# A change to a kernel

A Trainium2 kernel in raw Bass. Each change is traced through the code before it is run; then its result is given, and at the end why.

## The inputs

From the reference program:

~~~python
kernel_name = 'mk_flamingo_gated_d1_seqx_r4_6e7309'
~~~

The reference program's inputs, by name, type and shape:

~~~text
x: float32 [4, 512, 512]
ctx_2048: float32 [4, 512, 512]
mask_BxSx4224_bf0: bool [4, 512, 1056]
g_xattn: float32 [1]
g_ffn: float32 [1]
L0_xattn_wq: float32 [512, 512]
L0_xattn_wk: float32 [512, 512]
L0_xattn_wv: float32 [512, 512]
L0_xattn_wo: float32 [512, 512]
L0_ffn_up_weight: float32 [2048, 512]
L0_ffn_down_weight: float32 [512, 2048]
L0_ffn_up_scale: float32 [2048]
L0_ffn_down_scale: float32 [512]
L0_ffn_output_scale: float32 [1]
~~~

## The kernel

This version passes the check below. Parts that the changes do not touch are left out, as marked.

~~~python
from contextlib import ExitStack
import concourse.bass as bass
from concourse import mybir
F32 = mybir.dt.float32
F32R = mybir.dt.float32r
ALU = mybir.AluOpType
ACT = mybir.ActivationFunctionType
AX = mybir.AxisListType
P = 128
HI, LO = 0, 1
PASSES = ((HI, HI), (HI, LO), (LO, HI))
def gated_block(nc, x, x_turned, ctx_kv, ctx_turned, g_xattn, g_ffn, wk, wq, wv, wo, ffn_w, up_scale, down_scale,
                output_scale, out):
    BATCH, ROWS, DIM = x.shape
    HC = ffn_w.shape[0]
    HG = HC // 2
    RT = ROWS // P
    DC = DIM // P
    KEYS = ctx_kv.shape[1] + ROWS
    KC = KEYS // P
    EPS = 1e-5
# ... lines 22 to 28 stand in the diff
    PROJS_ALL = PROJS_FIRST + PROJS_BATCH * (BATCH - 1) + 2 * 4
    SPLIT = {W_K: 0, W_Q: DC, W_V: 2 * DC, W_O: 3 * DC}
    def turn0(b):
        return RT + TURNS_BATCH * b
    def proj0(b):
        return PROJS_FIRST + PROJS_BATCH * b
    row_tiles = "(r p) d -> p r d"
    x_v = x.rearrange("b (r p) d -> b p r d", p=P)
    ctx_v = ctx_kv.rearrange("b (r p) d -> b p r d", p=P)
    x_turned_v = x_turned.rearrange("b (c p) k -> b p c k", p=P)
    ctx_turned_v = ctx_turned.rearrange("b (c p) k -> b p c k", p=P)
    out_v = out.rearrange("b (r p) d -> p (b r) d", p=P)
    with ExitStack() as stack:
# ... lines 42 to 45 left out
        def sem(name):
            return stack.enter_context(nc.semaphore(name))
        A11, A12, A21, A22, S1, S2, S3, S4 = range(8)
# ... lines 49 to 51 left out
        def at(name, kb, shape, dt=F32):
            return nc.alloc_sbuf_tensor_at(name, shape, dt, offset=base + kb * KB)
        rows = at("rows", 0, [P, BATCH * RT, DIM])
        weights = at("weights", 32, [P, 4, 2, DC, DIM], F32R)
        four_x = at("four_x", 96, [P, 4, 2, DC, ROWS], F32R)
# ... lines 57 to 59 left out
        probsT = at("probsT", 160, [P, 2, KC, ROWS], F32R)
        probs = at("probs", 192, [P, RT, KEYS])
        first_normed = at("first_normed", 200, [P, RT, DIM])
        raw_ctx = at("raw_ctx", 208, [P, RT, DIM])
        normed = at("normed", 208, [P, RT, DIM])
        turned_x = at("turned_x", 208, [P, DC, ROWS])
        raw_w = at("raw_w", 216, [P, 1024])
        raw_late = at("raw_late", 204, [P, 1024])
        all_facts = at("all_facts", 216, [P, 2, ROWS])
        raw_q = at("raw_q", 120, [P, DC, ROWS])
        raw_new = at("raw_new", 152, [P, DC, ROWS])
        raw_t = at("raw_t", 176, [P, KC, ROWS])
        s3_op = at("s3_op", 216, [P, 2, 2, 2 * P], F32R)
        HALF = (slice(0, 2 * P), slice(2 * P, 4 * P))
        TOP, BOTTOM = slice(0, 2), slice(2, 4)
# ... lines 75 to 78 left out
        def q_left(i, s):
            if i == S3:
                return s3_op[:, s]
            buf, chunks, cols = {A11: (qT, TOP, 0), A12: (qT, BOTTOM, 0), A22: (qT, BOTTOM, 1), S1: (qT, TOP, 1),
                                 S2: (new_side, TOP, 0), S4: (new_side, TOP, 1)}[i]
            return buf[:, s, chunks, HALF[cols]]
        def t_place(i):
            k = (T1, T2, T3, T4).index(i)
            return slice(2 * k, 2 * k + 2)
        def key_right(i, s):
            if i in (B11, B21):
                return ctx_side[:, s, TOP if i == B11 else BOTTOM, :]
            if i == B22:
                return new_side[:, s, BOTTOM, :]
            return probsT[:, s, t_place(i), :]
        HR = 4
        hid_split = at("hid_split", 32, [P, HR, 2, ROWS], F32R)
        down_signs = at("down_signs", 48, [P, HC, DIM], F32R)
        ops_a = at("ops_a", 80, [P, 4, 2, 2, ROWS], F32R)
        ops_b = at("ops_b", 160, [P, 3, 2, 2, ROWS], F32R)
        hid1_slots = at("hid1", 112, [P, HC, ROWS])
        up_ops = at("up_ops", 144, [P, 2, 8, 2 * P], F32R)
        sums = at("sums", 184, [P, 3, ROWS])
        p1_copy, p17, p16 = (sums[:, i, :] for i in range(3))
        hid0 = at("hid0", 192, [P, HR, ROWS])
# ... lines 104 to 113 stand in the diff
            return hid1_slots[:, (q + HG) % HC, :]
        def right(i):
            return ops_a[:, i] if i < 4 else ops_b[:, i - 4]
        out_gain = sb("out_gain", [P, DIM])
        ident = sb("ident", [P, P])
        hid_gain = sb("hid_gain", [P, HC])
        stats = sb("stats", [P, RT, 6])
        mean_var = sb("mean_var", [P, RT, 2])
        var_eps = sb("var_eps", [P, RT])
        minus_half = sb("minus_half", [P, RT])
        eps = sb("eps", [P, RT])
        mean_rstd = sb("mean_rstd", [P, 2, RT])
        rstd = mean_rstd[:, 1, :]
        block_rows = nc.dram_tensor("block_rows", (BATCH, DIM, ROWS), F32).ap()
        block_rows_v = block_rows.rearrange("b (c p) k -> b p c k", p=P)
        squares_v = block_rows.rearrange("b (j a) (r i n) -> b i a r j n", a=SQ, i=P // SQ, n=SQ)
        rows_away = nc.dram_tensor("rows_away", (P, 2 * RT, DIM), F32).ap()
        row_facts = nc.dram_tensor("row_facts", (BATCH - 1, 2, RT, P), F32).ap()
# ... lines 132 to 142 left out
        ones = at("ones", 176, [P, 2 * P], mybir.dt.bfloat16)
# ... lines 144 to 156 left out
        small_in, ctx_in, out_stored = map(sem, ("small_in", "ctx_in", "out_stored"))
        x0_in = [sem(f"x0_in{i}") for i in range(RT)]
        x_in = {b: sem(f"x_in{b}") for b in range(1, BATCH)}
        wk_in = [sem(f"wk_in{i}") for i in range(DC)]
        w_in = {w: sem(f"w_in{w}") for w in (W_Q, W_V, W_O)}
        signs_in, late_in = sem("signs_in"), sem("late_in")
        means_out, facts_stored, facts_in, turned_x_in = map(sem, (
            "means_out", "facts_stored", "facts_in", "turned_x_in"))
        centred, turned_normed, next_hi, next_lo = map(sem, ("centred", "turned_normed", "next_hi", "next_lo"))
        ident_zero, ident_ready, half_ready = map(sem, ("ident_zero", "ident_ready", "half_ready"))
        tanh_done, gain_done = sem("tanh_done"), sem("gain_done")
        w_hi = sem("w_hi")
        w_ready = {w: sem(f"w_ready{w}") for w in (W_K, W_Q, W_V, W_O)}
        first_rstd = sem("first_rstd")
        turned, turn_hi, turn_lo = map(sem, ("turned", "turn_hi", "turn_lo"))
        proj_done, proj_hi, proj_lo, raw_kq = map(sem, ("proj_done", "proj_hi", "proj_lo", "raw_kq"))
        t_sums, t_hi, t_ready, s_sums, s_hi, s_ready = map(sem, (
            "t_sums", "t_hi", "t_ready", "s_sums", "s_hi", "s_ready"))
        scored, score_p1, score_c11, score_sums, max_done, exp_done = map(sem, (
            "scored", "score_p1", "score_c11", "score_sums", "max_done", "exp_done"))
        ctx_hi, ctx_ready = sem("ctx_hi"), sem("ctx_ready")
        stats_done, meanvar_done, eps_done, rstd_done, normed_done = map(sem, (
            "stats_done", "meanvar_done", "eps_done", "rstd_done", "normed_done"))
        inv_done, rowgain_done = sem("inv_done"), sem("rowgain_done")
        wo_done, attended = sem("wo_done"), sem("attended")
        signs_ready, left_ready = sem("signs_ready"), sem("left_ready")
        rows_spilled, rows_back = sem("rows_spilled"), sem("rows_back")
# ... lines 184 to 189 stand in the diff
        x_sums, x_hi, x_ready = map(sem, ("x_sums", "x_hi", "x_ready"))
        up_done, p1_out, up_sums, relu_done = map(sem, ("up_done", "p1_out", "up_sums", "relu_done"))
        hid_hi, hid_ready = sem("hid_hi"), sem("hid_ready")
        down_done, acc_out, acc_scaled, out_ready = map(sem, ("down_done", "acc_out", "acc_scaled", "out_ready"))
        odd_scaled, pool_scaled, pool_out_ready = map(sem, ("odd_scaled", "pool_scaled", "pool_out_ready"))
        last_scaled = sem("last_scaled")
        ones_ready = sem("ones_ready")
        LAST = RT * (BATCH - 1)
        LAST_DOWNS = [(q, r) for r in (0, 1) for q in (HC - 4, HC - 3, HC - 2)] + [(HC - 1, 0), (HC - 1, 1)] + [
            (q, r) for r in (2, 3) for q in (HC - 4, HC - 3, HC - 2, HC - 1)]
        PAIR_END = [(HC - 2, 0), (HC - 2, 1), (HC - 1, 0), (HC - 1, 1), (HC - 2, 2), (HC - 1, 2), (HC - 2, 3), (HC - 1, 3)]
        def accumulated(c, r):
            if c % 2:
# ... lines 203 to 210 left out
            return q // 2 + HG * (q % 2)
        def last_down(r):
            return RT * (HC * BATCH - 4) + LAST_DOWNS.index((HC - 1, r)) + 1
        AT_P1, AT_P7, AT_P6, AT_P2, AT_P5, AT_P4, AT_P3 = range(7)
        AT_P17, AT_P16, AT_C22, AT_C21, AT_C12 = range(5)
        X_ORDER = (B11, B21, B22, T1, T3, T2, T4)
        SIGNS = [("down", 0), ("down", 4), ("down", 1), ("down", 5), ("up", 0), ("up", 1)]
        LATE_DOWN = (2, 6, 3, 7)
        for i, block_index in enumerate(LATE_DOWN):
            SIGNS += [("down", block_index), ("up", i + 2)]
        SIGNS += [("up", g) for g in range(2 + len(LATE_DOWN), 2 * HG)]
        OWN_PLACE = [SIGNS.index(("down", i)) for i in LATE_DOWN[1:]]
# ... lines 223 to 228 stand in the diff
            return 4 * pair + SUM_ORDER[pair].index(i) + 1
        def right_raw(pair, i):
            b_half = raw_x[pair]
            b11, b21, b12, b22 = b_half[:, 0, 0:2, :], b_half[:, 0, 2:4, :], b_half[:, 1, 0:2, :], b_half[:, 1, 2:4, :]
            if pair == 0:
                return {B11: b11, B21: b21, B22: b22, T1: b11, T3: b12, T2: b22, T4: b21}[i]
            return {B11: b11, B21: b21, B22: b22, T1: b12, T3: normed[:, 0:2, :], T2: normed[:, 2:4, :], T4: b21}[i]
        def product_done(g, k):
            return 7 * g + k + 1
        def sum_done(g, k):
            return 5 * g + k + 1
        def x_at(pair, i):
            return 7 * pair + X_ORDER.index(i) + 1
        LAST_POOL, LAST_DVE = 0, (1, 2, 3)
        SCORE_ORDER = (A11, S3, A12, S2, S1, A22, S4)
# ... lines 244 to 250 stand in the diff
            return len(order) * b + order.index(i) + 1
        def product_scored(b, i, t):
            return 14 * b + 2 * SCORE_ORDER.index(i) + t + 1
        def score_sum(b, k, t):
            return 10 * b + 2 * k + t + 1
        def kq_out(b, e):
            return 2 * DC * b + e + 1
        def values_out(b, i):
            return 2 * DC * b + i + 1
        def tile_done(b, t):
            return RT * b + TILE_ORDER.index(t) + 1
        def turned_split(b):
# ... lines 263 to 267 left out
        def _(sp):
            def load_signs(n):
                kind, i = SIGNS[n]
                block = ffn_w[i if kind == "down" else HG + i % HG]
                if n in OWN_PLACE:
                    k = OWN_PLACE.index(n)
                    if k == 0:
                        sp.wait_ge(x_ready, 7)
                    else:
                        sp.wait_ge(signs_ready, OWN_PLACE[k - 1] + 1)
                    sp.dma_start(raw_late[:, :], block).then_inc(late_in, 16)
                else:
                    k = MAIN_PLACE.index(n)
                    if k >= 1:
                        sp.wait_ge(signs_ready, MAIN_PLACE[k - 1] + 1)
                    sp.dma_start(raw_w[:, :], block).then_inc(signs_in, 16)
# ... lines 284 to 293 left out
            sp.dma_start(raw_of[W_V], wv.rearrange(row_tiles, p=P)).then_inc(w_in[W_V], 16)
            for i, g in enumerate((g_xattn, g_ffn, output_scale)):
                sp.dma_start(gates_raw[:, i:i + 1], g.rearrange("(a n) -> a n", a=1).broadcast_to([P, 1])
                             ).then_inc(small_in, 16)
            sp.dma_start(out_gain[:, :], down_scale.rearrange("(a n) -> a n", a=1).broadcast_to([P, DIM])
                         ).then_inc(small_in, 16)
            sp.dma_start(hid_gain[:, :], up_scale).then_inc(small_in, 16)
            sp.wait_ge(w_ready[W_K], DC)
            sp.dma_start(rows[:, RT:2 * RT, :], x_v[1]).then_inc(x_in[1], 16)
            sp.wait_ge(w_ready[W_Q], DC)
            sp.dma_start(raw_of[W_O], wo.rearrange(row_tiles, p=P)).then_inc(w_in[W_O], 16)
            def store_squares(b, squares):
                sp.wait_ge(block_turned, RT * (b + 1))
# ... lines 307 to 312 stand in the diff
            def context_rows(b):
                sp.wait_ge(ctx_ready, turned_split(b) + 1)
                sp.wait_ge(t_sums, nth(T_SUMS, b, T4))
                sp.dma_start(raw_ctx[:, :, :], ctx_v[b]).then_inc(ctx_in, 16)
            def next_rows(b):
                sp.wait_ge(ctx_ready, values_split(b - 1) + 1)
                sp.dma_start(turned_x[:, :, :], x_turned_v[b]).then_inc(turned_x_in, 16)
            def next_facts(b):
                sp.wait_ge(rstd_done, b)
                sp.wait_ge(means_out, b)
                sp.dma_start(row_facts[b - 1].rearrange("s r p -> p s r"), mean_rstd[:, :, :],
                             allow_slow_non_contiguous=True).then_inc(facts_stored, 16)
                sp.wait_ge(facts_stored, 16 * b)
                sp.wait_ge(scored, product_scored(b - 1, S3, 1))
                sp.dma_start(all_facts[:, :, :], row_facts[b - 1:b].rearrange("a s r p -> a s (r p)").broadcast_to(
                    [P, 2, ROWS])).then_inc(facts_in, 16)
            for b in range(BATCH):
                context_rows(b)
                if b + 2 == BATCH:
                    sp.wait_ge(attended, 2 * RT)
                    sp.dma_start(rows_away, rows[:, 0:2 * RT, :]).then_inc(rows_spilled, 16)
                if b == 0:
# ... lines 335 to 354 stand in the diff
            for n in range(4, signs_at("down", 2)):
                load_signs(n)
            for g in (2, 3, 4):
                load_signs(signs_at("up", g) - 1)
                load_signs(signs_at("down", LATE_DOWN[g - 1]) - 1)
            store_squares(2, late_squares)
            load_signs(signs_at("up", 5) - 1)
            load_signs(signs_at("up", 6) - 1)
            sp.wait_ge(rows_spilled, 16)
            block_rows_back(2)
            load_signs(signs_at("up", 7) - 1)
            store_squares(3, late_squares)
            block_rows_back(3)
            for n in range(signs_at("up", 8) - 1, HG + 11):
                load_signs(n)
# ... lines 370 to 372 left out
            for n in range(HG + 11, HG + 13):
                load_signs(n)
            store(0)
            store(1)
            load_signs(HG + 13)
            store(2)
            store(3)
            load_signs(HG + 14)
            store(RT)
            store(RT + 1)
            load_signs(HG + 15)
# ... lines 384 to 393 left out
        def _(pool):
# ... lines 395 to 419 left out
            def weight_low(w, i):
                pool.wait_ge(w_hi, SPLIT[w] + i + 1)
                pool.tensor_tensor(weights[:, w, LO, i, :], raw_of[w][:, i, :], weights[:, w, HI, i, :].bitcast(F32),
                                   ALU.subtract).then_inc(w_ready[w], 1)
            def context_low(n):
                pool.wait_ge(ctx_hi, n + 1)
                pool.tensor_tensor(ctx_side[:, LO], raw_ctx[:, :, :], ctx_side[:, HI].bitcast(F32),
                                   ALU.subtract).then_inc(ctx_ready, 1)
# ... lines 428 to 454 left out
            def left_sums(g):
                a = up_ops[:, g % 2]
                pool.wait_ge(signs_ready, signs_at("up", g))
                pool.tensor_tensor(a[:, S3], a[:, A11].bitcast(F32), a[:, A21].bitcast(F32), ALU.subtract
                                   ).then_inc(left_ready, 1)
                pool.tensor_tensor(a[:, S1], a[:, A21].bitcast(F32), a[:, A22].bitcast(F32), ALU.add
                                   ).then_inc(left_ready, 1)
                pool.wait_ge(left_ready, 4 * g + 2)
                pool.tensor_tensor(a[:, S2], a[:, S1].bitcast(F32), a[:, A11].bitcast(F32), ALU.subtract
                                   ).then_inc(left_ready, 1)
                pool.wait_ge(left_ready, 4 * g + 3)
                pool.tensor_tensor(a[:, S4], a[:, A12].bitcast(F32), a[:, S2].bitcast(F32), ALU.subtract
# ... lines 467 to 479 left out
        def _(pe):
            def turn_job(n, tiles):
                if n >= RT:
                    pe.wait_ge(turn_lo, n - 3)
                bank = turn_bank(n)
                for k, tile in enumerate(tiles):
                    last = pe.transpose(bank[:, k * P:(k + 1) * P], tile, ident[:, :])
                last.then_inc(turned, 1)
            def cols(src):
                return [src[:, k * P:(k + 1) * P] for k in range(4)]
            def product(bank, lhs, rhs, start, stop):
                for i, (l, r) in enumerate(PASSES):
                    last = pe.matmul(bank, lhs(l), rhs(r), start=start and i == 0, stop=stop and i == 2)
                return last
            def proj_job(n, terms):
                for i, (lhs, rhs) in enumerate(terms):
# ... lines 496 to 499 left out
            def feature_major(w, e):
                return [(out_of(weights[:, w], e, c * P, (c + 1) * P), out_of(xT, c, 0, ROWS)) for c in range(DC)]
            def v_terms(r):
                return [(out_of(xT, c, r * P, (r + 1) * P), out_of(weights[:, W_V], c, 0, DIM)) for c in range(DC)]
            def attn_terms(e):
                new = [(out_of(new_side, r, e * P, (e + 1) * P), out_of(probsT, DC + r, 0, ROWS)) for r in range(RT)]
                old = [(out_of(ctx_side, r, e * P, (e + 1) * P), out_of(probsT, r, 0, ROWS)) for r in range(RT)]
                return new, old
            def score_bank(i, t):
                if i in (A11, A12):
                    return proj[:, t, :]
                return score[0 if i in (S3, A22) else 1][:, t, :]
            def score_product(b, i, t):
                for c in range(2):
                    for k, (l, r) in enumerate(PASSES):
                        last = pe.matmul(score_bank(i, t), q_left(i, l)[:, c, t * P:(t + 1) * P],
                                         key_right(SCORE_RIGHT[i], r)[:, c, :],
                                         start=i in (A11, S3, S2) and c == 0 and k == 0, stop=c == 1 and k == 2,
                                         skip_group_check=True)
                last.then_inc(scored, 1)
            def scores(b):
# ... lines 521 to 535 left out
                pe.wait_ge(s_ready, nth(S_LO, b, S2))
                for t in range(2):
                    score_product(b, S2, t)
# ... lines 539 to 543 left out
                pe.wait_ge(s_ready, nth(S_LO, b, A22))
                for t in range(2):
                    pe.wait_ge(score_sums, score_sum(b, AT_P17, t))
                    score_product(b, A22, t)
# ... lines 548 to 552 left out
            def turn_probs(b, i):
                t, side = TURN_ORDER[i]
                pe.wait_ge(exp_done, tile_done(b, t))
                turn_job(turn0(b) + i, cols(probs[:, t, side * 512:(side + 1) * 512]))
            def v_jobs(b):
                if b == 0:
                    pe.wait_ge(w_ready[W_V], DC)
                for r in range(RT):
                    if r < 2:
                        pe.wait_ge(score_c11, 2 * b + r + 1)
                    else:
                        pe.wait_ge(proj_lo, values_out(b, r - 2))
                    for i, (lhs, rhs) in enumerate(v_terms(r)):
                        last = product(proj_bank(proj0(b) + r), lhs, rhs, i == 0, i == DC - 1)
                    last.then_inc(proj_done, 1)
                    if r == 1:
                        pe.wait_ge(score_sums, 10 * (b + 1))
# ... lines 570 to 576 stand in the diff
                    for s in (HI, LO):
                        last = pe.matmul(bank, up_ops[:, g % 2, left, c * P:(c + 1) * P], right(i)[:, s, c, :],
                                         start=start and c == 0 and s == HI, stop=stop and c == 1 and s == LO,
                                         skip_group_check=True)
                last.then_inc(up_done, 1)
            def down(c, q, r):
                n = HC * c + q
                if r == 0:
                    pe.wait_ge(hid_ready, n + 1)
                if q == 0 and c == 0:
                    pe.wait_ge(attended, RT * (BATCH - 1) + r + 1)
                elif q == 0:
                    pe.wait_ge(acc_out if r % 2 else acc_scaled, 2 * (c - 1) + r // 2 + 1)
                for s in (HI, LO):
                    last = pe.matmul(wide(r), hid_split[:, n % HR, s, r * P:(r + 1) * P], down_signs[:, chunk_of(q), :],
                                     start=(q == 0 and s == HI), stop=(q == HC - 1 and s == LO))
# ... lines 593 to 595 left out
            def up_group(pair, j, piece):
# ... lines 597 to 619 left out
                up_product(g, AT_P6, c, S2, T2, True, True)
# ... lines 621 to 630 left out
                up_product(g, AT_P4, b, A22, T4, False, True)
# ... lines 632 to 637 left out
            def batch(b):
                last_batch = b + 1 == BATCH
                scores(b)
                v_jobs(b)
                n = proj0(b)
                pe.wait_ge(turn_lo, turn0(b) + RT)
                for e in range(DC):
                    new, old = attn_terms(e)
                    if e >= 1:
                        pe.wait_ge(proj_lo, values_out(b, DC + e - 2))
                    for i, (lhs, rhs) in enumerate(new):
                        if e == 0:
                            pe.wait_ge(proj_lo, values_out(b, max(i, 2)))
                        last = product(proj[:, e % 2, :], lhs, rhs, i == 0, False)
# ... lines 652 to 658 stand in the diff
                    last.then_inc(proj_done, 1)
                def out_piece(i):
                    c, r = i // RT, i % RT
                    if r == 0:
                        pe.wait_ge(proj_lo, values_out(b, DC + c))
                    if c == 0 and r == 0:
                        pe.wait_ge(score_sums, 10 * (b + 1))
                    last = product(wide(r), out_of(qT, c, r * P, (r + 1) * P),
                                   out_of(weights[:, W_O], c, 0, DIM), c == 0, c == DC - 1)
                    if c == DC - 1:
                        last.then_inc(wo_done, 1)
                    elif last_batch and c == 1 and r == RT - 1:
                        last.then_inc(half_out, 1)
# ... lines 672 to 691 left out
            def first_k_half(e, half, one_pass):
                i, (l, r) = one_pass
                cut = slice(half * 2 * P, (half + 1) * 2 * P)
# ... lines 695 to 701 left out
            PASS = list(enumerate(PASSES))
# ... lines 703 to 713 left out
            pe.wait_ge(turn_lo, 2)
# ... lines 715 to 735 left out
            pe.wait_ge(turn_lo, RT)
# ... lines 737 to 764 left out
        def _(act):
            def four(bank):
                return bank.rearrange("p (k n) -> p k n", n=P)
            def weight_high(w, i):
# ... lines 769 to 772 left out
                act.activation(weights[:, w, HI, i, :], raw_of[w][:, i, :], ACT.Copy).then_inc(w_hi, 1)
            def context_high(n):
                act.wait_ge(ctx_in, 16 * (n + 1))
                act.activation(ctx_side[:, HI], raw_ctx[:, :, :], ACT.Copy).then_inc(ctx_hi, 1)
            def turn_out(n, dst):
                act.wait_ge(turned, n + 1)
                act.activation(dst, four(turn_bank(n)), ACT.Copy).then_inc(turn_hi, 1)
            def proj_out(n, dst):
                act.wait_ge(proj_done, n + 1)
                act.activation(dst, proj_bank(n), ACT.Copy).then_inc(proj_hi, 1)
            def key_out(b, e):
                n = e if b == 0 else proj0(b - 1) + 8 + e
                act.wait_ge(proj_done, n + 1)
                act.activation(raw_new[:, e, :], proj_bank(n), ACT.Copy).then_inc(raw_kq, 1)
            def query_out(b, e):
                n = DC + e if b == 0 else proj0(b - 1) + 12 + e
                act.wait_ge(proj_done, n + 1)
                act.activation(raw_q[:, e, :], proj_bank(n), ACT.Copy, scale=SCALE).then_inc(raw_kq, 1)
            def t_high(b, i):
# ... lines 792 to 797 left out
                act.activation(key_right(i, HI), raw, ACT.Copy).then_inc(t_hi, 1)
            def s_high(b, i):
                if i == A11:
                    act.wait_ge(raw_kq, kq_out(b, DC + 1))
                    dst, raw = q_left(A11, HI), raw_a11
                elif i == A12:
                    act.wait_ge(raw_kq, kq_out(b, DC + 3))
                    dst, raw = qT[:, HI, BOTTOM, :], raw_q[:, BOTTOM, :]
                else:
                    act.wait_ge(s_sums, nth(S_SUMS, b, i))
                    dst, raw = q_left(i, HI), {S1: raw_s1, S2: raw_s2, S3: raw_s3, S4: raw_s4}[i]
                act.activation(dst, raw, ACT.Copy).then_inc(s_hi, 1)
# ... lines 810 to 825 left out
            def first_products_out(b):
                s_high(b, A12)
                s_high(b, S2)
                if b >= 2:
                    act.wait_ge(block_turned, RT * (b - 1))
                for t in range(2):
                    act.wait_ge(scored, product_scored(b, A11, t))
                    act.activation(probs[:, t, 512:1024], proj[:, t, :], ACT.Copy).then_inc(score_p1, 1)
                s_high(b, S4)
                s_high(b, S1)
                if b == 0:
                    for i in range(DC):
                        weight_high(W_V, i)
                for t in range(2):
                    act.wait_ge(scored, product_scored(b, A12, t))
                    act.activation(probs[:, t, 0:512], proj[:, t, :], ACT.Copy).then_inc(score_c11, 1)
            def exponentials(b, t):
                act.wait_ge(max_done, tile_done(b, t))
                act.activation(probs[:, t, :], probs[:, t, :], ACT.Exp,
                               bias=neg_max[:, t:t + 1], accum_out=row_sum[:, t:t + 1]).then_inc(exp_done, 1)
# ... lines 846 to 851 stand in the diff
                    act.wait_ge(late_in, 16 * (OWN_PLACE.index(n) + 1))
                else:
                    act.wait_ge(signs_in, 16 * (MAIN_PLACE.index(n) + 1))
                if kind == "down":
                    dst = down_signs[:, 2 * i:2 * i + 2, :].rearrange("p j n -> p (j n)")
                else:
                    dst = up_ops[:, i % 2, A11:A22 + 1, :].rearrange("p k n -> p (k n)")
                    if i == 0:
                        act.wait_ge(new_read, 1)
                    if i >= 2:
                        act.wait_ge(up_done, 7 * (i - 1))
                src = raw_late[:, :] if n in OWN_PLACE else raw_w[:, :]
                act.activation(dst, src, ACT.Sign).then_inc(signs_ready, 1)
            def right_high(pair, i):
# ... lines 866 to 873 left out
                act.activation(right(i)[:, HI], right_raw(pair, i), ACT.Copy).then_inc(x_hi, 1)
            def rows_out(n, r, dst):
                turn_out(n, dst[:, HI, :, r * P:(r + 1) * P])
            def batch(b):
# ... lines 878 to 880 left out
                act.wait_ge(scored, product_scored(b, A12, 1))
# ... lines 882 to 884 left out
                exponentials(b, 2)
                if last_batch:
                    take_signs(1)
                exponentials(b, 3)
                exponentials(b, 0)
                proj_out(m, new_side[:, HI, 0, :])
                exponentials(b, 1)
                if last_batch:
                    take_signs(2)
                proj_out(m + 1, new_side[:, HI, 1, :])
                for i in range(RT):
                    probs_out(b, i)
                proj_out(m + 2, new_side[:, HI, 2, :])
# ... lines 898 to 905 stand in the diff
                    proj_out(m + 5, qT[:, HI, 1, :])
                    right_high(0, B21)
                    right_high(0, B22)
                    proj_out(m + 6, qT[:, HI, 2, :])
                    right_high(0, T1)
                    take_signs(4)
                    proj_out(m + 7, qT[:, HI, 3, :])
                    right_high(0, T3)
                    right_high(0, T2)
                    right_high(0, T4)
                    take_signs(5)
                    return
                if b == 0:
# ... lines 919 to 922 left out
                for e in range(DC):
                    proj_out(m + 4 + e, qT[:, HI, e, :])
                    if e == (2 if b == 0 else 1):
                        act.wait_ge(turned_normed, b + 1)
                        act.activation(xT[:, HI], turned_x[:, :, :], ACT.Copy).then_inc(next_hi, 1)
# ... lines 928 to 953 left out
            def hidden_high(c, q):
# ... lines 955 to 959 left out
                act.activation(hid_split[:, n % HR, HI, :], src, ACT.Copy).then_inc(hid_hi, 1)
            def accumulator_out(c, r):
# ... lines 962 to 964 left out
                act.activation(scaled(c, r), wide(r), ACT.Copy).then_inc(acc_out, 1)
            def relus(pair, j):
# ... lines 967 to 972 left out
                act.activation(p1_copy, proj[:, g % 2, :], ACT.Copy).then_inc(p1_out, 1)
# ... lines 974 to 1023 left out
            act.activation(scaled(BATCH - 1, LAST_POOL), wide(LAST_POOL), ACT.Copy).then_inc(acc_out, 1)
        @block.vector
        def _(dve):
            def four(bank):
                return bank.rearrange("p (k n) -> p k n", n=P)
            def turn_out(n, dst):
                dve.wait_ge(turn_hi, n + 1)
                dve.tensor_tensor(dst(LO), four(turn_bank(n)), dst(HI).bitcast(F32), ALU.subtract
                                  ).then_inc(turn_lo, 1)
            def proj_out(b, i, dst):
                dve.wait_ge(proj_hi, values_out(b, i))
                dve.tensor_tensor(dst(LO), proj_bank(proj0(b) + i), dst(HI).bitcast(F32), ALU.subtract
# ... lines 1036 to 1040 left out
            def t_sum(b, i):
# ... lines 1042 to 1051 left out
                dve.tensor_tensor(raw_t[:, t_place(i), :], plus, minus, ALU.subtract).then_inc(t_sums, 1)
            def t_low(b, i):
                raw = raw_new[:, BOTTOM, :] if i == B22 else raw_t[:, t_place(i), :]
                dve.wait_ge(t_hi, nth(T_HI, b, i))
                dve.tensor_tensor(key_right(i, LO), raw, key_right(i, HI).bitcast(F32), ALU.subtract).then_inc(t_ready, 1)
            def s_sum(b, i):
                dst, one, op, two = {S3: (raw_s3, raw_a11, ALU.subtract, raw_a21),
                                     S2: (raw_s2, raw_a22, ALU.subtract, raw_s3),
                                     S4: (raw_s4, raw_a12, ALU.subtract, raw_s2),
# ... lines 1061 to 1064 left out
                elif i == S2:
                    dve.wait_ge(raw_kq, kq_out(b, DC + 3))
                    dve.wait_ge(s_ready, nth(S_LO, b, S3))
                elif i == S4:
                    dve.wait_ge(s_sums, nth(S_SUMS, b, S2))
                dve.tensor_tensor(dst, one, two, op).then_inc(s_sums, 1)
            def s_low(b, i):
                raw = {A11: raw_a11, A12: raw_a12, A22: raw_a22, S1: raw_s1, S2: raw_s2, S3: raw_s3, S4: raw_s4}[i]
                dve.wait_ge(s_hi, nth(S_HI, b, A12 if i == A22 else i))
                dve.tensor_tensor(q_left(i, LO), raw, q_left(i, HI).bitcast(F32), ALU.subtract).then_inc(s_ready, 1)
            def sum_scores(b, k, t):
                side = {AT_P17: NEW, AT_P16: OLD, AT_C22: NEW, AT_C21: OLD, AT_C12: NEW}[k]
                tile = t if k == AT_C12 else t + 2
                dst = probs[:, tile, side * 512:(side + 1) * 512]
                last_product = {AT_P17: S3, AT_P16: S2, AT_C22: S1, AT_C21: A22, AT_C12: S4}[k]
                bank = score[0 if k in (AT_P17, AT_C21) else 1][:, t, :]
                if k == AT_P17 and t == 0 and b >= 2:
                    dve.wait_ge(squares_out[b - 2], STORED)
                if k in (AT_P17, AT_P16):
                    plus = probs[:, t, 512:1024]
                    dve.wait_ge(score_p1, 2 * b + t + 1)
                else:
                    plus = dst
                    dve.wait_ge(score_sums, score_sum(b, {AT_C22: AT_P17, AT_C21: AT_P16, AT_C12: AT_P16}[k], t))
                dve.wait_ge(scored, product_scored(b, last_product, t))
                dve.tensor_tensor(dst, bank, plus, ALU.add).then_inc(score_sums, 1)
            def maxima(b, t):
                if t < 2:
                    dve.wait_ge(score_c11, 2 * b + t + 1)
                    dve.wait_ge(score_sums, score_sum(b, AT_C12, t))
                else:
                    dve.wait_ge(score_sums, score_sum(b, AT_C21, t - 2))
                dve.reduce_max(neg_max[:, t:t + 1], probs[:, t, :], AX.X, negate=True).then_inc(max_done, 1)
# ... lines 1098 to 1103 stand in the diff
                t_sum(b, T2)
                t_sum(b, T4)
                t_low(b, T3)
            def queries(b):
                s_sum(b, S3)
                s_low(b, A11)
                s_low(b, S3)
                t_low(b, T1)
                t_low(b, T2)
                s_sum(b, S2)
                s_sum(b, S4)
                s_low(b, A12)
                s_low(b, S2)
# ... lines 1117 to 1120 left out
                s_low(b, A22)
# ... lines 1122 to 1133 left out
            def norm_turned(b):
                dve.wait_ge(facts_in, 16 * b)
                dve.wait_ge(turned_x_in, 16 * b)
                dve.tensor_tensor(turned_x[:, :, :], turned_x[:, :, :],
                                  all_facts[:, 0:1, :].broadcast_to([P, DC, ROWS]), ALU.subtract).then_inc(centred, 1)
                dve.wait_ge(centred, b)
                dve.tensor_tensor(turned_x[:, :, :], turned_x[:, :, :],
                                  all_facts[:, 1:2, :].broadcast_to([P, DC, ROWS]), ALU.mult).then_inc(turned_normed, 1)
            def next_rows_low(b):
                dve.wait_ge(next_hi, b)
                dve.tensor_tensor(xT[:, LO], turned_x[:, :, :], xT[:, HI].bitcast(F32), ALU.subtract
# ... lines 1145 to 1148 left out
                    dve.wait_ge(facts_stored, 16 * (n - 1))
                dve.tensor_copy(mean_rstd[:, 0, :], mean_var[:, :, 0]).then_inc(means_out, 1)
            def block_row_stats(f, tiles=RT):
                for t in range(f, f + tiles):
                    dve.bn_stats(block_stats[:, t % RT, :], rows[:, t, :]).then_inc(block_stats_done, 1)
            def block_row_moments(n):
                dve.wait_ge(block_stats_done, RT * n + RT)
                for r in range(RT):
                    dve.bn_aggr(block_mean_var[:, r, :], block_stats[:, r, :]).then_inc(block_moments, 1)
            def turn_squares(f, tile_normed, squares):
                dve.wait_ge(block_rstd_done, f // RT + 1)
                dve.tensor_scalar(tile_normed, rows[:, f, :], block_mean_var[:, f % RT, 0:1],
                                  block_rstd[:, f % RT:f % RT + 1], ALU.subtract, ALU.mult).then_inc(block_normed, 1)
# ... lines 1162 to 1168 stand in the diff
                if f == 3 * RT:
                    dve.wait_ge(squares_out[2], STORED)
                turn_squares(f, late_normed[:, f % 2, :], late_squares[:, f % RT, :])
            def right_sum(pair, i):
                b_half = raw_x[pair]
                b11, b21, b12, b22 = b_half[:, 0, 0:2, :], b_half[:, 0, 2:4, :], b_half[:, 1, 0:2, :], b_half[:, 1, 2:4, :]
                t1, t2 = right_raw(pair, T1), right_raw(pair, T2)
                plus, minus = {T1: (b12, b11), T3: (b22, b12), T2: (b22, t1), T4: (b21, t2)}[i]
                if i == SUM_ORDER[pair][0]:
                    dve.wait_ge(block_in[2 * pair], 16)
                    dve.wait_ge(block_in[2 * pair + 1], 16)
                if i == T1 and pair == 0:
                    dve.wait_ge(x_ready, x_at(pair, B11))
# ... lines 1182 to 1188 left out
                dve.tensor_tensor(right_raw(pair, i), plus, minus, ALU.subtract).then_inc(x_sums, 1)
            def right_low(pair, i):
                dve.wait_ge(x_hi, x_at(pair, i))
                dve.tensor_tensor(right(i)[:, LO], right_raw(pair, i), right(i)[:, HI].bitcast(F32), ALU.subtract
# ... lines 1193 to 1200 left out
            def batch(b):
                last_batch = b + 1 == BATCH
                queries(b)
                if b == 0:
                    dve.wait_ge(x_in[1], 16)
                    norm_stats(RT, 1)
                sum_scores(b, AT_C22, 0)
                if b == 0:
                    norm_stats(RT + 1, 1)
                sum_scores(b, AT_C22, 1)
                if b == 0:
                    norm_stats(RT + 2, 1)
                sum_scores(b, AT_C21, 0)
                maxima(b, 2)
# ... lines 1215 to 1221 stand in the diff
                if b == 0:
                    norm_stats(RT + 3, 1)
                    norm_moments(1)
                    means(1)
                proj_out(b, 1, chunk(new_side, 1))
                for i in range(RT):
# ... lines 1228 to 1235 stand in the diff
                if b == 0:
                    dve.wait_ge(tanh_done, 1)
                dve.tensor_scalar(row_gain[:, :], row_inv[:, :], gates[:, 0:1], None, ALU.mult
                                  ).then_inc(rowgain_done, 1)
                if b in (1, 2):
                    block_row_stats(RT * (b - 1))
                    block_row_moments(b - 1)
                if last_batch:
                    block_row_stats(2 * RT)
                    block_row_moments(2)
                    proj_out(b, 4, chunk(qT, 0))
                    right_low(0, B11)
                    proj_out(b, 5, chunk(qT, 1))
# ... lines 1249 to 1286 left out
            def first_weight_low(w, i):
                dve.wait_ge(w_hi, SPLIT[w] + i + 1)
                dve.tensor_tensor(weights[:, w, LO, i, :], raw_of[w][:, i, :], weights[:, w, HI, i, :].bitcast(F32),
                                  ALU.subtract).then_inc(w_ready[w], 1)
            def first_norm(r):
                dve.wait_ge(first_rstd, r + 1)
                dve.tensor_scalar(first_normed[:, r, :], rows[:, r, :], mean_var[:, r, 0:1], rstd[:, r:r + 1],
                                  ALU.subtract, ALU.mult).then_inc(normed_done, 1)
# ... lines 1295 to 1310 left out
            dve.tensor_tensor(ctx_side[:, LO], raw_ctx[:, :, :], ctx_side[:, HI].bitcast(F32), ALU.subtract
# ... lines 1312 to 1326 left out
            def hidden_low(c, q):
# ... lines 1328 to 1330 left out
                dve.tensor_tensor(hid_split[:, n % HR, LO, :], src, hid_split[:, n % HR, HI, :].bitcast(F32),
                                  ALU.subtract).then_inc(hid_ready, 1)
# ... lines 1333 to 1470 left out
def kernel(**inputs):
# ... lines 1472 to 1476 left out
    for name, a in laid_out(inputs).items():
        arrays[f"in_{name}"] = a
        args.append(nc.dram_tensor(f"in_{name}", a.shape, _mybir.dt.from_np(a.dtype), kind="ExternalInput").ap())
    shape = inputs['x'].shape
    args.append(nc.dram_tensor("result", tuple(shape), _mybir.dt.float32, kind="ExternalOutput").ap())
# ... lines 1482 to 1484 left out
~~~

## The check

Each version is built for the chip and then run in the instruction-level simulator with its race detector on. The run must end, and the outputs must be finite and agree with the reference within bounds. A version can fail by a data race, a semaphore race, a deadlock, NaN or inf, wrong values, a read of memory that it has not written, or a refusal by the build. The simulator fills memory that was never written with NaN and refuses most reads of bytes that still belong to an earlier tile. The race detector takes semaphore waits and drains, with what follows from them, as order. Queue order serves between TensorE's matmuls and transposes, except in the row-tile case below; on another engine it does not order a compute instruction's write after an earlier compute instruction's read, whatever the distance. It also counts as data races, when nothing orders them, two engines on one PSUM bank and 32-partition quadrant, reads included; two matmuls from different row tiles of one tiling mode into one bank and quadrant; and two Pool instructions in which different Q7 cores both read or both write the same 16 partitions, the cores being counted from each operand's start partition. A wait on an engine's compute instruction covers its earlier compute instructions. Most reads of SBUF or PSUM bytes last written under another tensor's name are refused, padding included.

## Change 1, to the kernel above

~~~diff
--- before.py
+++ after.py
@@ -22,7 +22,7 @@
     SCALE = float(DIM) ** -0.5
     assert RT == 4 and DC == 4 and KC == 8 and HC == 16 and BATCH == 4
     W_O, W_K, W_Q, W_V = range(4)
-    TURNS_BATCH = 2 * RT
+    TURNS_BATCH = 2 * RT - 2
     TURNS_ALL = RT + TURNS_BATCH * BATCH
     PROJS_FIRST = 2 * DC
     PROJS_BATCH = 4 * 4
@@ -104,10 +104,16 @@
         raw_x = [at("raw_x0", 192, [P, 2, DC, ROWS]), at("raw_x1", 0, [P, 2, DC, ROWS])]
         scaled_all = at("scaled", 200, [P, RT, DIM])
         SQ = 32
+        SQUARED = (2, 3)
         pair_normed = at("pair_normed", 192, [P, RT, DIM])
         pair_squares = at("pair_squares", 200, [P, RT, DIM])
         late_normed = at("late_normed", 200, [P, 2, DIM])
         late_squares = normed
+        probs_squares = at("probs_squares", 164, [P, len(SQUARED), ROWS])
+        squares_placed = at("squares_placed", 176, [P, KC, ROWS])
+        probs_rows = nc.dram_tensor("probs_rows", (BATCH, len(SQUARED), ROWS, P), F32).ap()
+        probs_rows_v = probs_rows.rearrange("b t (c p) q -> b t p c q", p=P)
+        probs_squares_v = probs_rows.rearrange("b t (j n) (i a) -> b t i n j a", n=SQ, a=SQ)
         def scaled(c, r):
             return normed[:, r, :] if c == 1 else scaled_all[:, r, :]
         def hid1(q):
@@ -184,6 +190,8 @@
         block_stats_done, block_moments, block_eps, block_rstd_done = map(sem, (
             "block_stats_done", "block_moments", "block_eps", "block_rstd_done"))
         block_normed, block_turned = sem("block_normed"), sem("block_turned")
+        probs_squared, probs_out_done, placed, placed_hi, placed_lo = map(sem, (
+            "probs_squared", "probs_out_done", "placed", "placed_hi", "placed_lo"))
         squares_out = [sem(f"squares_out{f}") for f in range(BATCH)]
         block_in = [sem(f"block_in{b}") for b in range(BATCH)]
         new_read, half_out = sem("new_read"), sem("half_out")
@@ -223,6 +231,7 @@
         MAIN_PLACE = [n for n in range(len(SIGNS)) if n not in OWN_PLACE]
         def signs_at(kind, i):
             return SIGNS.index((kind, i)) + 1
+        PLACED = (slice(None), slice(0, RT), slice(SQUARED[0] * P, (SQUARED[1] + 1) * P))
         STORED = 16 * (P // SQ)
         SUM_ORDER = ((T1, T3, T2, T4), (T3, T1, T2, T4))
         def summed(pair, i):
@@ -244,7 +253,7 @@
         SCORE_RIGHT = {A11: B11, S3: T3, A12: B21, S2: T2, S1: T1, A22: T4, S4: B22}
         TILE_ORDER = (2, 3, 0, 1)
         OLD, NEW = 0, 1
-        TURN_ORDER = ((2, NEW), (3, NEW), (0, NEW), (1, NEW), (2, OLD), (3, OLD), (0, OLD), (1, OLD))
+        TURN_ORDER = ((2, NEW), (3, NEW), (0, NEW), (1, NEW), (0, OLD), (1, OLD))
         T_SUMS, T_HI, T_LO = (T1, T3, T2, T4), (T1, T3, T2, T4, B22), (T3, T1, T2, T4, B22)
         S_SUMS, S_HI, S_LO = (S3, S2, S4, S1), (A11, S3, A12, S2, S4, S1), (A11, S3, A12, S2, S1, A22, S4)
         def nth(order, b, i):
@@ -307,6 +316,16 @@
                 for i in range(P // SQ):
                     sp.dma_start(squares_v[b, i], squares[i * SQ:(i + 1) * SQ].rearrange(
                         "a r (j n) -> a r j n", n=SQ)).then_inc(squares_out[b], 16)
+            def place_squares(b):
+                for k, t in enumerate(SQUARED):
+                    sp.wait_ge(probs_squared, len(SQUARED) * b + k + 1)
+                    for i in range(P // SQ):
+                        sp.dma_start(probs_squares_v[b, k, i], probs_squares[i * SQ:(i + 1) * SQ, k].rearrange(
+                            "n (j a) -> n j a", a=SQ)).then_inc(probs_out_done, 16)
+                sp.wait_ge(scored, product_scored(b, A22, 1))
+                for k, t in enumerate(SQUARED):
+                    sp.wait_ge(probs_out_done, STORED * len(SQUARED) * (b + 1))
+                    sp.dma_start(squares_placed[:, 0:RT, t * P:(t + 1) * P], probs_rows_v[b, k]).then_inc(placed, 16)
             def block_rows_back(b):
                 sp.wait_ge(squares_out[b], STORED)
                 sp.dma_start(raw_x[b // 2][:, b % 2], block_rows_v[b]).then_inc(block_in[b], 16)
@@ -335,20 +354,24 @@
                     sp.wait_ge(w_ready[W_V], DC)
                     sp.dma_start(rows[:, 3 * RT:4 * RT, :], x_v[3]).then_inc(x_in[3], 16)
                     next_rows(1)
+                    place_squares(0)
                     next_facts(1)
                     sp.wait_ge(w_ready[W_O], DC)
                     sp.dma_start(rows[:, 2 * RT:3 * RT, :], x_v[2]).then_inc(x_in[2], 16)
                 elif b + 1 < BATCH:
                     next_facts(b + 1)
                     next_rows(b + 1)
+                    place_squares(b)
                 if b + 1 < BATCH:
                     sp.wait_ge(next_lo, b + 1)
                     sp.dma_start(raw_ctx[:, :, :], ctx_turned_v[b + 1]).then_inc(ctx_in, 16)
                 if b in (1, 2):
                     store_squares(b - 1, pair_squares)
             sp.wait_ge(scored, product_scored(BATCH - 1, S3, 1))
-            for n in range(4):
+            for n in range(3):
                 load_signs(n)
+            place_squares(BATCH - 1)
+            load_signs(3)
             sp.wait_ge(turned, TURNS_ALL)
             block_rows_back(0)
             block_rows_back(1)
@@ -570,7 +593,7 @@
                         for i in range(RT):
                             turn_probs(b, i)
                     if r == 3:
-                        for i in range(RT, 2 * RT):
+                        for i in range(RT, TURNS_BATCH):
                             turn_probs(b, i)
             def up_product(g, k, bank, left, i, start, stop):
                 for c in range(2):
@@ -652,7 +675,8 @@
                     if last_batch and e == DC - 1:
                         last.then_inc(new_read, 1)
                     if e == 0:
-                        pe.wait_ge(turn_lo, turn0(b) + 2 * RT)
+                        pe.wait_ge(turn_lo, turn0(b) + TURNS_BATCH)
+                        pe.wait_ge(placed_lo, b + 1)
                         pe.wait_ge(ctx_ready, values_split(b) + 1)
                     for i, (lhs, rhs) in enumerate(old):
                         last = product(proj[:, e % 2, :], lhs, rhs, False, i == RT - 1)
@@ -846,6 +870,9 @@
             def probs_out(b, i):
                 t, side = TURN_ORDER[i]
                 turn_out(turn0(b) + i, probsT[:, HI, 4 * side:4 * side + 4, t * P:(t + 1) * P])
+            def placed_out(b):
+                act.wait_ge(placed, 16 * len(SQUARED) * (b + 1))
+                act.activation(probsT[:, HI][PLACED], squares_placed[PLACED], ACT.Copy).then_inc(placed_hi, 1)
             def take_signs(n):
                 kind, i = SIGNS[n]
                 if n in OWN_PLACE:
@@ -898,8 +925,9 @@
                 if last_batch:
                     take_signs(3)
                 proj_out(m + 3, new_side[:, HI, 3, :])
-                for i in range(RT, 2 * RT):
+                for i in range(RT, TURNS_BATCH):
                     probs_out(b, i)
+                placed_out(b)
                 if last_batch:
                     proj_out(m + 4, qT[:, HI, 0, :])
                     right_high(0, B11)
@@ -1098,6 +1126,15 @@
             def probs_out(b, i):
                 t, side = TURN_ORDER[i]
                 turn_out(turn0(b) + i, lambda s: probsT[:, s, 4 * side:4 * side + 4, t * P:(t + 1) * P])
+            def square_probs(b, k):
+                dve.wait_ge(exp_done, tile_done(b, SQUARED[k]))
+                if k == 0:
+                    dve.wait_ge(scored, product_scored(b, S2, 1))
+                dve.transpose(probs_squares[:, k, :], probs[:, SQUARED[k], 0:ROWS]).then_inc(probs_squared, 1)
+            def placed_low(b):
+                dve.wait_ge(placed_hi, b + 1)
+                dve.tensor_tensor(probsT[:, LO][PLACED], squares_placed[PLACED], probsT[:, HI][PLACED].bitcast(F32),
+                                  ALU.subtract).then_inc(placed_lo, 1)
             def keys(b):
                 t_sum(b, T1)
                 t_sum(b, T3)
@@ -1162,7 +1199,7 @@
                 dve.wait_ge(block_normed, f + 1)
                 dve.transpose(squares, tile_normed).then_inc(block_turned, 1)
             def turn_pair_squares(b):
-                dve.wait_ge(turned, turn0(b + 1) + 2 * RT)
+                dve.wait_ge(turned, turn0(b + 1) + TURNS_BATCH)
                 for r in range(RT):
                     turn_squares(RT * b + r, pair_normed[:, r, :], pair_squares[:, r, :])
             def turn_late_squares(f):
@@ -1215,7 +1252,9 @@
                 sum_scores(b, AT_C21, 1)
                 sum_scores(b, AT_C12, 0)
                 maxima(b, 3)
+                square_probs(b, 0)
                 maxima(b, 0)
+                square_probs(b, 1)
                 sum_scores(b, AT_C12, 1)
                 maxima(b, 1)
                 proj_out(b, 0, chunk(new_side, 0))
@@ -1228,8 +1267,9 @@
                     probs_out(b, i)
                 proj_out(b, 2, chunk(new_side, 2))
                 proj_out(b, 3, chunk(new_side, 3))
-                for i in range(RT, 2 * RT):
+                for i in range(RT, TURNS_BATCH):
                     probs_out(b, i)
+                placed_low(b)
                 dve.wait_ge(exp_done, RT * b + RT)
                 dve.reciprocal(row_inv[:, :], row_sum[:, :]).then_inc(inv_done, 1)
                 dve.wait_ge(inv_done, b + 1)
~~~

### Trace

1. Hunks in diff order.
- `TURNS_BATCH` goes from 8 to 6, so `turn0(b)` = 4 + 6b and `TURNS_ALL` = 28.
- New SBUF names are `probs_squares` at 164 KB and `squares_placed` at 176 KB. New DRAM is `probs_rows`, with two views.
- New semaphores are `probs_squared`, `probs_out_done`, `placed`, `placed_hi`, `placed_lo`.
- `PLACED` selects all partitions, chunks 0:4 and columns 256:512.
- `TURN_ORDER` drops (2, OLD) and (3, OLD).
- SP gains `place_squares(b)`: 8 stores to DRAM, then 2 loads back. It is called once per batch, and in the last batch between `load_signs(2)` and `load_signs(3)`.
- PE makes two turns fewer and waits for `placed_lo`.
- ACT gains `placed_out`. DVE gains `square_probs` and `placed_low`, and `turn_pair_squares` changes its count.

2. Turn counts. Batch 0 uses jobs 4 to 9, batch 1 jobs 10 to 15, batch 3 jobs 22 to 27. PE issues i = 0..3 after r = 1 and i = 4, 5 after r = 3. ACT and DVE take the same i ranges. The wait `turn_lo >= turn0(b) + TURNS_BATCH` is 10 for batch 0, which is met after job 9. The first wait, `turn0(b) + RT` = 8, is met after job 7. `turn_bank` is left out. The counts agree.

3. Is the block transpose right? A DVE transpose works on 32×32 blocks (the Trainium skill, VectorE page), so `probs_squares[32i+n, 32j+a]` holds `probs[32i+a, 32j+n]`. The store view has key = 32j+n and query = 32i+a, indexed `i n j a`. The source slice is rows n, then (j a). These match. The load takes key = (c p) to partition p, chunk c, columns t*128. For t = 2 that is 256:384 and for t = 3 it is 384:512, exactly `PLACED`. Keys 0:512 are the OLD side, chunks 0 to 3. The values are right if the bytes survive.

4. Bytes. `probsT` is 2 × 8 × 512 × 4 = 32 KB, 160 to 192. HI chunk c starts at 160 + 2c KB, and LO starts at 176 KB. `probs_squares` is 2 × 512 × 4 = 4 KB, 164 to 168, which is HI chunks 2 and 3 over all 512 columns. `squares_placed` coincides with the LO half.

5. May DVE write `probs_squares` over the score operand? T2 occupies `t_place` chunks 2:4 and is read by product S2. The line `dve.wait_ge(scored, product_scored(b, S2, 1))` orders both transposes after that read. Their source, `probs` tile 2 or 3, is covered by `exp_done`. This place closes.

6. May the load write LO chunks 0:4? T1 (chunks 0:2) and T2 (2:4) are read by S1 and S2, both before A22 in `SCORE_ORDER`. SP waits for `product_scored(b, A22, 1)`. The remaining product, S4, reads B22 from `new_side`. `raw_t` shares the bytes, and its low parts were made before those products. The DVE LO writes of `probs_out(b, 4)` and `(b, 5)` touch columns 0:256 only, while the load touches 256:512. They are disjoint.

7. Who holds `probs_squares` until the four stores per tile have read it? SP issues `sp.dma_start(probs_squares_v[b, k, i], probs_squares[i * SQ:(i + 1) * SQ, k]...).then_inc(probs_out_done, 16)`. The only wait on `probs_out_done` is on SP, at 16 × 4 × 2 × (b+1) = 128 for batch 0. Others learn of it through `placed`, whose only waiter is ACT's `placed_out(b)`.
ACT's order is `probs_out` 0..3, `proj_out(m + 2)`, `proj_out(m + 3)`, `probs_out` 4, 5, then `placed_out(b)`.
`probs_out(b, 4)` has t = 0 and side = OLD, so it writes `probsT[:, HI, 0:4, 0:128]`. Chunks 2 and 3 of that, bytes 164 to 164.5 KB and 166 to 166.5 KB, are `probs_squares[:, 0, 0:128]` and `probs_squares[:, 1, 0:128]`. `probs_out(b, 5)` writes columns 128:256 of the same chunks. Both happen before ACT waits on `placed`.

8. Is there an indirect order from the stores to that ACT write? `turn_out` waits only on `turned, n + 1`. PE's job 8 waits on `turn_lo`, on `exp_done` for tile 0, and in `v_jobs` on `proj_lo` at `values_out(b, 1)`. That last wait covers DVE's earlier transposes, so the writing of `probs_squares` is ordered, but not the DMA reads. These stores signal completion through `probs_out_done`, and in batches 0 to 2 no printed PE, ACT or DVE line before this point waits on something SP issues after them.
In batch 1, `next_facts(2)` and `next_rows(2)` are issued before `place_squares(1)`. The next `ctx_in` load follows `next_lo`, which comes from the later conversion of `turned_x`. In batch 0, `facts_in` follows the stores, but it feeds `norm_turned(1)`, and ACT's printed wait on `turned_normed` comes after these turns.
The unprinted ACT lines 882 to 884 are unchanged, so they cannot name the new semaphores.

9. Does the last batch differ? `load_signs(3)` is issued after SP waited for all stores, and ACT's `take_signs(3)` precedes `proj_out(m + 3)` and `probs_out` 4. The order exists in batch 3. Batches 0 to 2 have no such sign load. In those, the store reads and the ACT writes overlap in bytes with no ordering between them.

10. Later ACT writes: `placed_out` writes HI chunks 0:4, columns 256:512, after `placed` reaches 32(b+1). That follows all stores, so this part is ordered. `placed_low` writes LO in place at the same element addresses it reads, after `placed_hi`. PE reads OLD chunks after `placed_lo`.

11. Deadlock? In the last batch SP waits for `probs_squared` 8. DVE gives this after the exponentials of tiles 2 and 3. The sign loads ACT needs before then, `take_signs(1)` and `take_signs(2)`, are issued earlier. In batch 0 `place_squares(0)` delays `next_facts(1)` only, and nothing printed before the transposes needs that. No cycle appears.

12. Operand legality: the DVE transpose is fp32, SBUF to SBUF, 128 × 512, both divisible by 32. The DMA views keep partitions in dim 0. No refusal is visible.

13. Weighing: the arithmetic, counts and progress hold. The fault is the ACT write of `probsT` HI chunks 2 and 3, columns 0:256, against the unfinished DMA reads of `probs_squares`, first in batch 0 and again in 1 and 2. The race detector judges by ordering, so timing does not hide it. The forecast is a data race.

Verdict before the run: it fails with a data race (chance of passing: 7 in 100).

### Result

The version failed with a data race.

~~~text
RaceCondition: Single-core race (core 0)
WRITE(probsT_52) without proper synchronization with prior op READ(probs_squares_79) that updates probs_out_done to 16, but this WRITE only waited on probs_out_done >= 0. The prior op is SDMA packets on HWDGE queue of SP (qSPDynamicHW) engines 0,1,2,3,4,5,6,7,8,9,10,11,12,13,14,15 (#21 on engine 0).
Prior Instruction I-113 :  SP DMACopy wait:S[probs_squared]>=1 out=[dt.float32@probs_rows_set:[[128, 32], [4096, 16], [1, 32]]] in=[dt.float32@probs_squares_79_set:[[1024, 32], [32, 16], [1, 32]]] queue=qSPDynamicHW mode=Copy oob_is_err=True cce_op=AluOpType.bypass single_packet=False ant_dge_precooked=True  update:S[probs_out_done]+=16
Current Instruction I-3818 : ACT Activation wait:S[turned]>=9 out=[dt.float32r@probsT_52_set:[[8192, 128], [512, 4], [1, 128]]] in=[dt.float32@turn_set:[[1024, 128], [1, 512]], 0, 1, 0] func=ActivationFunctionType.Copy  update:S[turn_hi]++1
~~~

## Trying a fix

Step 7 found this fault: I-113 is the first store of `probs_squares`, taking `probs_out_done` to 16, and I-3818, `turned`>=9, is `probs_out(0, 4)` writing `probsT` with no wait on that semaphore. ACT needs all 128 of a batch first, since both squares lie there.

~~~diff
--- before.py
+++ after.py
@@ -926,4 +926,5 @@
                     take_signs(3)
                 proj_out(m + 3, new_side[:, HI, 3, :])
+                act.wait_ge(probs_out_done, STORED * len(SQUARED) * (b + 1))
                 for i in range(RT, TURNS_BATCH):
                     probs_out(b, i)
~~~

The wait orders every store of the batch before both ACT writes. Later stores follow SP's own wait for the same count, so the semaphore does not race. `placed_out` already needed these stores, and SP waits on nothing that turns 4 and 5 produce in the printed lines, so no deadlock appears. The left-out `turn_bank` with six turns per batch, and a second race hidden by the first, remain the risk. Chance of passing: 83 in 100.

The patched version passed the check.

The pass confirms that the added wait cures the race, and the check finds no fault in `turn_bank` and no second race; the patched version was not run on a chip. The forecast is too wide in "SP waits on nothing that turns 4 and 5 produce": `sp.wait_ge(turned, TURNS_ALL)` counts batch 3's, but after the stores. In batches 1 and 2 `store_squares` also waits for `block_turned`, which DVE raises only after its wait for `turned` at `turn0(b + 1) + TURNS_BATCH`. These waits also come after the stores of the batch whose turns they need. ACT's two OLD turn copies can no longer overlap the stores. No other printed place needs mending.

## Why change 1 failed

The deciding rule is stated in the Trainium skill's DMA page: the ordering a kernel author has is the completion semaphore, and once the full increment has arrived, the data has landed. Before the change no DMA read these bytes at this point: PE was the reader, in S2, and ACT's wait on `turned` covers PE's earlier instructions. That wait carries no news of SP's stores. A chip may thus overwrite bytes not yet read and send wrong probabilities to DRAM; how often is not run.

The trace in hindsight. Steps 7 and 8 decided the case.

Step 11 is false where it says `place_squares(0)` "delays `next_facts(1)` only". SP also issues the load of `x_v[2]` and the `raw_ctx` load of `ctx_turned_v[1]` after it. The patched version keeps that order and passes, so no deadlock follows. Step 11 also counts `take_signs(2)` among what ACT needs before the exponentials of tiles 2 and 3, but it stands after `exponentials(b, 1)`; only `take_signs(1)` stands between those two.

The pass of the patched version settles, for the check, the open doubts on values, counts, operand legality and the reuse of the LO half. Step 8 rested partly on unprinted ACT lines. That they cannot name the new semaphores rules out a direct wait only; that no indirect one exists in batch 0 is settled by the message. The message names batch 0; that batches 1 and 2 race as well rests on the code, since no run shows it.

To carry over. When a scratch tensor is laid over a live buffer and drained by DMA, find for every later writer of those bytes, on each engine, what orders it after the DMA's reads, as here a wait that follows from the DMA's full completion count. A wait placed after some of those writes does not cover them.
